# A change to a kernel

A Trainium2 kernel in raw Bass. Each change is traced through the code before it is run; then its result is given, and at the end why.

## The inputs

From the reference program:

~~~python
kernel_name = 'mk_cond_seq_d2_seqx_r4_5d115a'
~~~

The reference program's inputs, by name, type and shape:

~~~text
x: float32 [8, 256, 256]
cond_1024: float32 [8, 256]
fside_BxSx3_0: float32 [8, 256, 3]
L0_cond_norm1_w: float32 [256]
L0_cond_qkv_w: float32 [768, 256]
L0_cond_q_norm_w: float32 [16]
L0_cond_k_norm_w: float32 [16]
L0_cond_proj_w: float32 [256, 256]
L0_cond_proj_b: float32 [256]
L0_cond_norm2_w: float32 [256]
L0_cond_w1: float32 [682, 256]
L0_cond_w3: float32 [682, 256]
L0_cond_w2: float32 [256, 682]
L0_cond_ada_w: float32 [1536, 256]
L0_cond_ada_b: float32 [1536]
L1_cond_W_mod: float32 [256, 1536]
L1_cond_b_mod: float32 [1536]
L1_cond_W_qkv: float32 [256, 3072]
L1_cond_W_out: float32 [1024, 256]
L1_cond_b_out: float32 [256]
L1_cond_W1: float32 [256, 1024]
L1_cond_b1: float32 [1024]
L1_cond_W2: float32 [1024, 256]
L1_cond_b2: float32 [256]
~~~

## The kernel

This version passes the check below. Parts that the changes do not touch are left out, as marked.

~~~python
from contextlib import ExitStack
import math
import numpy as np
import concourse.bass as bass
from concourse import mybir
F32 = mybir.dt.float32
F32R = mybir.dt.float32r
ALU = mybir.AluOpType
ACT = mybir.ActivationFunctionType
AX = mybir.AxisListType
P = 128
NB = 8
# ... lines 13 to 15 left out
FT = D // P
HEADS = 16
UNITS = HEADS // 2
FF0 = 682
FF0P = 768
QK_ROWS = 64
LAYERS = [
    dict(dh=16, eps=1e-6, hid=FF0P // P, inner=256, qkv=768, scale=16 ** -0.5),
    dict(dh=64, eps=1e-5, hid=1024 // P, inner=1024, qkv=3072, scale=64 ** -0.5),
]
class Signal:
    def __init__(self, sem, per):
        self.sem, self.per = sem, per
    def wait(self, eng, b, k):
        v = b * self.per + k
        if isinstance(v, int) and v <= 0:
            return
        eng.wait_ge(self.sem, v)
def bcast(ap, axis, n):
    a = ap.unsqueeze(axis)
    shape = list(a.shape)
    shape[axis] = n
    return a.to_broadcast(shape)
def at(n, off):
    m = n + off
    return [] if isinstance(m, int) and not 0 <= m < NB else [m]
def unit_at(n, v):
# ... lines 43 to 63 stand in the diff
    return [(name, off) for name, off in pairs if at(n, off)]
def build_layer(nc, L, x_src, y_dst, w, scratch):
    cfg = LAYERS[L]
    DH, HID, INNER, QKV = cfg["dh"], cfg["hid"], cfg["inner"], cfg["qkv"]
    KO = INNER // P
    QS = 2
    NMOD = 6 * D
    ctx = ExitStack()
    with ctx:
        def sb(name, shape, dt=F32):
            return ctx.enter_context(nc.sbuf_tensor(f"{name}_{L}", shape, dt))
        def ps(name):
            return ctx.enter_context(nc.psum_tensor(f"{name}_{L}", [P, 512], F32))
        def sem(name):
            return ctx.enter_context(nc.semaphore(f"{name}_{L}"))
        shapes = dict(wqkv=[P, FT, QKV], wo=[P, KO, D], w1=[P, FT, HID * P], w2=[P, HID, D])
        if L == 0:
            shapes["w3"] = [P, FT, HID * P]
        hi = {k: sb(f"{k}_hi", s, F32R) for k, s in shapes.items()}
        lo = {k: sb(f"{k}_lo", s, F32R) for k, s in shapes.items()}
        CH = 1536
        chunks = []
        for k in ["wqkv", "wo", "w1", "w3", "w2"]:
            if k in shapes:
# ... lines 88 to 128 left out
        ahi = sb("ahi", [P, HID, NTOK], F32R)
        alo = sb("alo", [P, HID, NTOK], F32R)
# ... lines 131 to 144 left out
        else:
# ... lines 146 to 148 left out
            b1c = sb("b1c", [P, HID])
        T = [ps("T0"), ps("T1")]
# ... lines 151 to 177 left out
        sw_ok = sig("sw_ok", HID)
        ot_hi, ot_lo = sig("ot_hi", KO), sig("ot_lo", KO)
        pj_gated = sig("pj_gated", TT)
        a_full, a_hi, a_lo = sig("a_full", HID), sig("a_hi", HID), sig("a_lo", HID)
        if L == 1:
            x2b_ok = sig("x2b_ok", 1)
        if L == 0:
            sq_ok, hsum_ok, m2_ok = sig("sq_ok", TT), sig("hsum_ok", TT), sig("m2_ok", TT)
            qraw_ok, hss_ok, hr_ok, qn_ok, m1_ok, qf_ok = (
                sig("qraw_ok", TT), sig("hss_ok", TT), sig("hr_ok", TT), sig("qn_ok", TT), sig("m1_ok", TT), sig("qf_ok", TT))
            st_hi, st_lo, qkT_ok, tanh_ok = (
                sig("st_hi", 2 * TT), sig("st_lo", 2 * TT), sig("qkT_ok", 8), sig("tanh_ok", HID))
        else:
            qk_hi, qk_lo = sig("qk_hi", 8), sig("qk_lo", 8)
        last_read = {f"xnT{i}": (h_full, i + 1) for i in range(FT)}
        last_read |= {f"h2T{i}": (h2_full, i + 1) for i in range(FT)}
        last_read |= {f"pj{i}": (pj_gated, i + 1) for i in range(TT)}
        last_read |= {f"w2{i}": (w2_gated, i + 1) for i in range(TT)}
        v_order = [0, 1] if L == 0 else [0, 2, 1, 3]
        last_read |= {f"v{i}": (vs_ok if L == 0 else v_lo, j + 1) for j, i in enumerate(v_order)}
        if L == 0:
            last_read |= {f"qk{i}": (qraw_ok, i + 1) for i in range(TT)}
            last_read |= {f"qkT{i}": (qkT_ok, i + 1) for i in range(8)}
            last_read |= {f"hid{i}": (a_full, i + 1) for i in range(HID)}
            hh_read = vs_ok
# ... lines 203 to 209 stand in the diff
        assert per_body == len(DENSE[L]) and per_body % 2 == 0
        def uses_of(n):
            return uses[n if isinstance(n, int) else loop_from]
        def uses_before(n):
            if isinstance(n, int):
                return sum(len(uses[i]) for i in range(FIRST, n)), 0
            return sum(len(uses[i]) for i in range(FIRST, loop_from)), n - loop_from
        def bank_of(n, name):
            pos = [x for x, _ in uses_of(n)].index(name)
            return pos, (uses_before(n)[0] + pos) % 2
        def t_claim(eng, n, name):
            pos, bank = bank_of(n, name)
            before = [(n, x) for x in uses_of(n)[:pos]]
            m = n - 1
            while len(before) < 2 and not (isinstance(m, int) and m < FIRST):
                before = [(m, x) for x in uses_of(m)] + before
                m = m - 1
            if len(before) >= 2:
                body_, (former, off) = before[-2]
                s_, k = last_read[former]
                s_.wait(eng, body_ + off, k)
            return T[bank], t_full[bank]
        def t_read(eng, n, name):
            pos, bank = bank_of(n, name)
# ... lines 234 to 329 left out
        def _(pool):
# ... lines 331 to 352 left out
            def h_low(n):
                for ft in range(FT):
                    low(hlo[:, ft, :], hfull[:, ft, :], hhi[:, ft, :], h_lo, h_hi, n, ft + 1, hh_read, 0)
            def h2_low(b):
                for ft in range(FT):
                    low(h2lo[:, ft, :], h2full[:, ft, :], h2hi[:, ft, :], h2_lo, h2_hi, b, ft + 1, a_full, 0)
            def head_norm(n, t):
                power(hr[:, t, :], hss[:, t, :], hr_ok, hss_ok, n, t + 1)
            def cos_part(n, t):
                st_lo.wait(pool, n - 1, 2 * t + 2)
                qn_ok.wait(pool, n, t + 1)
                o4 = m1[:, t, :].rearrange("p (q h d) -> p q h d", q=2, h=HEADS)
                i4 = qn[:, t, :].rearrange("p (q h d) -> p q h d", q=2, h=HEADS)
                g.tensor_tensor(o4, i4, bcast(cs[:, t, 0, :, :], 2, HEADS), ALU.mult).then_inc(m1_ok.sem, 1)
            def a_low(b, i):
                if L == 0:
                    low(alo[:, i, :], afull[:, i % 2, :], ahi[:, i, :], a_lo, a_hi, b, i + 1, w2_gated, 0)
                else:
                    j = i // 2
                    if i % 2 == 0:
                        low(alo[:, i, :], afull[:, j % 2, 0:256], ahi[:, i, :], a_lo, a_hi, b, i + 1, w2_gated, 0)
                    else:
                        low(alo[:, i, :], afull[:, j % 2, 256:512], ahi[:, i, :], a_lo, a_hi, b, i + 1, w2_gated, 0)
            def norm1_n(n):
                power(rstd[:, :], msq[:, :], rstd1, ms1, n, 1)
            def norm2_b(b):
                power(rstd2[:, :], msq2[:, :], rs2, ms2, b, 1)
            def body(n):
# ... lines 381 to 386 stand in the diff
                        head_norm(f, 0)
                        head_norm(f, 1)
                        cos_part(f, 0)
                    for b in at(n, -1):
                        norm2_b(b)
                    for f in at(n, 1):
# ... lines 393 to 405 stand in the diff
                    for f in at(n, 1):
# ... lines 407 to 419 stand in the diff
        def _(act):
            a = nc.scalar
            if L == 0:
                act.wait_ge(trig_red, 1)
                a.activation(trig[:, :, :, :], ang[:, :, :, :], ACT.Sin).then_inc(trig_sin, 1)
            else:
                act.wait_ge(const_in, 16 * 5)
                a.activation(cact[:, :, :], cT[:, :, :], ACT.Tanh, scale=0.5).then_inc(mod_silu, 1)
            for n, (k, c, m) in enumerate(chunks):
                act.wait_ge(raw_in[n % 2], 16 * (n // 2 + 1))
                dst = hi[k][:, :, :].rearrange("p a b -> p (a b)")[:, c:c + m]
                a.copy(dst, raw[n % 2][:, 0:m]).then_inc(raw_hi, 1)
            def high(out, full, ok, full_ok, b, k, read, rk):
                read.wait(act, b, rk)
                full_ok.wait(act, b, k)
                a.copy(out, full).then_inc(ok.sem, 1)
            def h_high(n):
                for ft in range(FT):
                    high(hhi[:, ft, :], hfull[:, ft, :], h_hi, h_full, n, ft + 1, hh_read, 0)
            def h2_high(b):
                for ft in range(FT):
                    high(h2hi[:, ft, :], h2full[:, ft, :], h2_hi, h2_full, b, ft + 1, a_full, 0)
            def ot_high(n, i):
                av_full.wait(act, n, 4 * i + 4 if L == 0 else i + 1)
                pj_gated.wait(act, n, 0)
                if L == 0:
                    a.copy(othi[:, i, :], V[i % 2][:, 0:NTOK]).then_inc(ot_hi.sem, 1)
                else:
                    for hh in range(2):
                        r = slice(64 * hh, 64 * hh + 64)
                        ins = a.copy(othi[r, i, :], V[i % 2][r, 256 * hh:256 * hh + 256])
                    ins.then_inc(ot_hi.sem, 1)
# ... lines 452 to 455 left out
            def v_evac(n, b, i):
                bank = t_read(act, n, f"v{i}")
                if L == 0:
                    v_hi.wait(act, b, 0)
                    a.copy(vs[:, i, :], bank[:, 0:256]).then_inc(vs_ok.sem, 1)
                else:
                    av_full.wait(act, b - 1, 4 + 4 * (i % 2))
                    a.copy(vhi[:, i // 2, (i % 2) * 8:(i % 2) * 8 + 8, :].rearrange("p h d -> p (h d)"), bank[:, :]).then_inc(v_hi.sem, 1)
# ... lines 464 to 485 left out
            def qk_high(n, b, u):
                bank = t_read(act, n, f"qk{u}")
                s_full.wait(act, b, 2 * (u - QS + 1))
                a.copy(qkhi[:, u % QS, :], bank[:, :]).then_inc(qk_hi.sem, 1)
# ... lines 490 to 504 left out
            def hid_act(n, b, i):
                if L == 0:
                    bank = t_read(act, n, f"hid{i}")
                    a_full.wait(act, b, i - 1)
                    a.activation(th[:, i % 2, :], bank[:, 0:256], ACT.Tanh, scale=0.5).then_inc(tanh_ok.sem, 1)
                else:
                    bank = t_read(act, n, f"hid{i}")
                    a_lo.wait(act, b, 2 * i - 2)
                    for j in range(2):
                        ins = a.activation(afull[:, i % 2, 256 * j:256 * j + 256], bank[:, 256 * j:256 * j + 256],
                                           ACT.Gelu, bias=b1c[:, 2 * i + j:2 * i + j + 1])
                        ins.then_inc(a_full.sem, 1)
            def hid_high(b, i):
                a_full.wait(act, b, 2 * i + 2)
                w2_gated.wait(act, b, 0)
                for j in range(2):
                    ins = a.copy(ahi[:, 2 * i + j, :], afull[:, i % 2, 256 * j:256 * j + 256])
                    ins.then_inc(a_hi.sem, 1)
            def a_high(b, i):
                high(ahi[:, i, :], afull[:, i % 2, :], a_hi, a_full, b, i + 1, w2_gated, 0)
            def body(n):
                for u in range(UNITS):
                    if L == 0:
                        if u == 0:
                            for f in at(n, 1):
                                h_high(f)
                        if u == 1:
                            for f in at(n, 1):
                                qkv_raw(n, f, 0)
                                qkv_raw(n, f, 1)
                        if u == 2:
# ... lines 536 to 564 stand in the diff
                        if u == 0:
                            for b in at(n, -1):
                                ot_high(b, 1)
                            for m in at(n, 0):
                                v_place(m)
                        if u == 3:
                            for f in at(n, 1):
                                stack_high(f, 0)
                        if u == 4:
                            for f in at(n, 1):
                                stack_high(f, 1)
                        if u == 5:
                            for m in at(n, 0):
                                ot_high(m, 0)
# ... lines 579 to 611 stand in the diff
            v = nc.vector
            setup_steps = []
            def done(ins):
                ins.then_inc(mod_chain, 1)
                setup_steps.append(ins)
                dve.wait_ge(mod_chain, len(setup_steps))
            dve.wait_ge(s_ident, 2)
            if L == 0:
                dve.wait_ge(trig_in, 48)
                freq = [1.0, 0.01]
                a_v = ang[:, 1, :, :].rearrange("p n (a h) -> p n a h", h=2)
                for h in range(2):
                    done(v.tensor_scalar(a_v[:, :, :, h], pos[:, :, :], freq[h], None, ALU.mult))
                magic = 1.5 * 2 ** 23
                c1 = 6.28125
                c2 = round((2 * math.pi - c1) * 2 ** 21) / 2 ** 21
                c3 = 2 * math.pi - c1 - c2
                sa, ca, kt = ang[:, 1, :, :], ang[:, 0, :, :], kk[:, 0, :, :]
                done(v.tensor_scalar(kt, sa, 1 / (2 * math.pi), magic, ALU.mult, ALU.add))
                done(v.tensor_scalar(kt, kt, magic, None, ALU.subtract))
                for c in (c1, c2, c3):
                    done(v.scalar_tensor_tensor(out=sa, in0=kt, scalar=-c, in1=sa, op0=ALU.mult, op1=ALU.add))
                pi = 3.1415925
                done(v.tensor_scalar(sa, sa, pi, -pi, ALU.min, ALU.max))
# ... lines 636 to 710 left out
            def norm1_stats(n):
                x_loaded.wait(dve, n, 16)
                norm_stats(stat1, n, x_in, stat, aggr, msq[:, :], ms1)
            def norm1(n):
                rstd1.wait(dve, n, 1)
                h_full.wait(dve, n, 0)
                normed(xn, x_in, aggr, rstd, xn_ok)
            def norm2_stats(b):
                x2_ok.wait(dve, b, TT)
                norm_stats(stat2s, b, x2, stat2, aggr2, msq2[:, :], ms2)
            def norm2(b):
                rs2.wait(dve, b, 1)
                h2_full.wait(dve, b, 0)
                normed(xn2, x2, aggr2, rstd2, xn2_ok)
# ... lines 725 to 731 left out
            def ot_low(n, i):
                ot_hi.wait(dve, n, i + 1)
                pj_gated.wait(dve, n, 0)
                for r, c in [(slice(0, P), 0)] if L == 0 else [(slice(0, 64), 0), (slice(64, P), 256)]:
                    ins = v.tensor_tensor(otlo[r, i, :], V[i % 2][r, c:c + NTOK], othi[r, i, :].bitcast(F32), ALU.subtract)
                ins.then_inc(ot_lo.sem, 1)
            def residual1(n, b):
                par2.wait(dve, b, 32)
                xr_ok.wait(dve, b, 1)
                y_ok.wait(dve, b, 0)
                for t in range(TT):
                    bank = t_read(dve, n, f"pj{t}")
                    v.tensor_tensor(x2[:, t, :], bank[:, 0:D], gates1[:, 1, :], ALU.mult).then_inc(pj_gated.sem, 1)
                    pj_gated.wait(dve, b, t + 1)
                    v.tensor_tensor(x2[:, t, :], x2[:, t, :], xr[:, t, :], ALU.add).then_inc(x2_ok.sem, 1)
            def add_bias2(b):
                par3.wait(dve, b, 16)
                xn2_ok.wait(dve, b, TT)
                v.tensor_tensor(x2[:, :, :], x2[:, :, :], bcast(gates2[:, 1, :], 1, TT), ALU.add).then_inc(x2b_ok.sem, 1)
            def residual2(n, b, t):
                y_stored.wait(dve, b, 0)
                if L == 1:
                    x2b_ok.wait(dve, b, 1)
                par3.wait(dve, b, 16)
                bank = t_read(dve, n, f"w2{t}")
                v.tensor_tensor(yo[:, t, :], bank[:, 0:D], gates2[:, 0, :], ALU.mult).then_inc(w2_gated.sem, 1)
                w2_gated.wait(dve, b, t + 1)
                v.tensor_tensor(yo[:, t, :], yo[:, t, :], x2[:, t, :], ALU.add).then_inc(y_ok.sem, 1)
# ... lines 760 to 796 left out
            def qk_low(n, b, u):
                bank = T[bank_of(n, f"qk{u}")[1]]
                qk_hi.wait(dve, b, u + 1)
                s_full.wait(dve, b, 2 * (u - QS + 1))
                v.tensor_tensor(qklo[:, u % QS, :], bank[:, :], qkhi[:, u % QS, :].bitcast(F32), ALU.subtract).then_inc(qk_lo.sem, 1)
# ... lines 802 to 812 left out
                rd_ok.wait(dve, b, u + 1)
                for hh in range(2):
                    for t in range(TT):
                        x = pq[:, (2 * u + hh) % 4, t * 256:(t + 1) * 256]
                        ins = v.tensor_scalar(x, x, rinv[:, u % 2, hh, t:t + 1], None, ALU.mult)
                    ins.then_inc(pn_ok.sem, 1)
            def pt_low(b, u):
                av_full.wait(dve, b, u)
                for hh in range(2):
                    p_hi.wait(dve, b, 2 * u + hh + 1)
                    v.tensor_tensor(pt[1][:, hh, :], PB[hh][:, :], pt[0][:, hh, :].bitcast(F32), ALU.subtract).then_inc(p_lo.sem, 1)
            def v_low(n, b, i):
                bank = T[bank_of(n, f"v{i}")[1]]
                v_hi.wait(dve, b, v_order.index(i) + 1)
                av_full.wait(dve, b - 1, 4 + 4 * (i % 2))
                sl = lambda x: x[:, i // 2, (i % 2) * 8:(i % 2) * 8 + 8, :].rearrange("p h d -> p (h d)")
                v.tensor_tensor(sl(vlo), bank[:, :], sl(vhi).bitcast(F32), ALU.subtract).then_inc(v_lo.sem, 1)
            def body(n):
                for u in range(UNITS):
                    if L == 0:
                        if u == 0:
                            for f in at(n, 1):
                                par1.wait(dve, f, par1.per)
                                modulated(n - 1, f, "xnT", hfull, ab1, h_full, h_hi, h_lo)
# ... lines 837 to 859 stand in the diff
                        maxima(m, v_)
                    for m, v_ in unit_at(n, u + 1):
                        normalise(m, v_)
# ... lines 863 to 870 stand in the diff
                                head_squares(f, 1)
                        if u == 2:
                            for b in at(n, -1):
                                residual1(n, b)
                                norm2_stats(b)
# ... lines 876 to 886 stand in the diff
                                head_add(f, 1)
# ... lines 888 to 932 stand in the diff
                    tanh_ok.wait(dve, b, j + 1)
                    v.scalar_tensor_tensor(out=t1[:, j % 2, :], in0=th[:, j % 2, :], scalar=1.0, in1=bank[:, 0:256],
                                           op0=ALU.add, op1=ALU.mult).then_inc(sw_ok.sem, 1)
                for j in (i, i + 1):
                    bank = T[bank_of(n, f"hid{j}")[1]]
                    sw_ok.wait(dve, b, j + 1)
                    a_lo.wait(dve, b, j - 1)
                    v.scalar_tensor_tensor(out=afull[:, j % 2, :], in0=bank[:, 256:512], scalar=0.5, in1=t1[:, j % 2, :],
                                           op0=ALU.mult, op1=ALU.mult).then_inc(a_full.sem, 1)
            bodies(dve, body)
        @block.tensor
        def _(pe):
            mm = nc.tensor.matmul
            pe.wait_ge(mod_silu, 2)
            pe.wait_ge(s_ident, 2)
            for h in range(2):
                pe.wait_ge(mod_in[h], 16)
                for j in range(2):
                    bank = (T, S)[h][j]
                    modw = raw[h].rearrange("p (k n) -> p k n", k=FT)
                    for k in range(FT):
                        ins = mm(bank[0:NB, 0:384], cact[:, k, :], modw[:, k, j * 384:(j + 1) * 384], start=(k == 0), stop=(k == FT - 1))
                ins.then_inc(mod_mm, 1)
# ... lines 956 to 981 left out
            def qk0(n, b, t):
                h_lo.wait(pe, b, FT)
                h_hi.wait(pe, b, FT)
                bank, full = t_claim(pe, n, f"qk{t}")
                tok_major(bank, (hhi, hlo), wp["wqkv"], t, 0, 512, FT).then_inc(full, 1)
            def values(n, b, i):
                h_lo.wait(pe, b, FT)
                h_hi.wait(pe, b, FT)
                bank, full = t_claim(pe, n, f"v{i}")
                t, c, m = (i, 512, 256) if L == 0 else (i // 2, 2048 + 512 * (i % 2), 512)
                tok_major(bank, (hhi, hlo), wp["wqkv"], t, c, c + m, FT).then_inc(full, 1)
            def qk1(n, b, u):
                h_lo.wait(pe, b, FT)
                h_hi.wait(pe, b, FT)
                bank, full = t_claim(pe, n, f"qk{u}")
                for q in range(2):
                    c = q * 1024 + u * P
                    for k in range(FT):
                        ins = split_mm(bank[:, q * 256:(q + 1) * 256], [x[:, k, c:c + P] for x in wp["wqkv"]],
                                       [x[:, k, :] for x in (hhi, hlo)], k == 0, k == FT - 1)
                ins.then_inc(full, 1)
# ... lines 1003 to 1008 left out
            def hidden(n, b, tiles_):
                h2_lo.wait(pe, b, FT)
                h2_hi.wait(pe, b, FT)
                for i in tiles_:
                    bank, full = t_claim(pe, n, f"hid{i}")
                    for j in range(2):
                        ws, c = (wp["w3" if j else "w1"], i * P) if L == 0 else (wp["w1"], (2 * i + j) * P)
                        for k in range(FT):
                            ins = split_mm(bank[:, j * 256:(j + 1) * 256], [x[:, k, c:c + P] for x in ws],
                                           [x[:, k, :] for x in (h2hi, h2lo)], k == 0, k == FT - 1)
                    ins.then_inc(full, 1)
            def down(n, b, t):
                a_lo.wait(pe, b, HID)
                a_hi.wait(pe, b, HID)
                bank, full = t_claim(pe, n, f"w2{t}")
                tok_major(bank, (ahi, alo), wp["w2"], t, 0, D, HID).then_inc(full, 1)
            def qkT0(n, b, i):
# ... lines 1026 to 1041 left out
            def scores(n, u):
                if L == 0:
                    qkT_ok.wait(pe, n, 4 if u < 4 else 8)
                else:
                    qk_lo.wait(pe, n, u + 1)
# ... lines 1047 to 1057 left out
                    for kt in range(TT):
                        for t in range(TT):
                            ins = nc.tensor.transpose(PB[hh][:, kt * 256 + t * P:kt * 256 + (t + 1) * P],
                                                      pq[:, (2 * u + hh) % 4, t * 256 + kt * P:t * 256 + (kt + 1) * P], ident[:, :])
                    ins.then_inc(p_full.sem, 1)
            def weigh(n, u):
                v_ok.wait(pe, n, 2 if L == 0 or u < 4 else 4)
                if L == 0:
                    ot_lo.wait(pe, n - 1, 1 + u // 4)
                else:
                    ot_lo.wait(pe, n, u - 1)
                for hh in range(2):
                    p_ok.wait(pe, n, 2 * u + hh + 1)
                    h = 2 * u + hh
                    for kt in range(TT):
                        ks = slice(kt * 256, (kt + 1) * 256)
                        if L == 0:
                            r = 32 * (u % 4)
                            ins = mm(V[u // 4][r:r + 32, 0:NTOK], vz[:, kt, h, :], pt[0][:, hh, ks], start=(hh + kt == 0), stop=(hh + kt == 2))
                        else:
                            out = V[u % 2][:, 256 * hh:256 * hh + 256]
                            ins = split_mm(out, [x[:, kt, 2 * u:2 * u + 2, :].rearrange("p h d -> p (h d)") for x in (vhi, vlo)], [x[:, hh, ks] for x in pt], kt == 0, kt == TT - 1)
                ins.then_inc(av_full.sem, 1)
            def body(n):
# ... lines 1082 to 1147 stand in the diff
    y = out.rearrange("b (t p) d -> b p t d", p=P)
    mid = nc.dram_tensor("tokens_between", [NB, NTOK, D], F32, kind="Internal").ap().rearrange("b (t p) d -> b p t d", p=P)
    layers = []
    for L, names in enumerate([
        dict(wqkv="qkvT0", wo="projT0", w1="w1T0", w3="w3T0", w2="w2T0", wmod="adaT0"),
        dict(wqkv="W_qkv", wo="W_out", w1="W1", w2="W2", wmod="W_mod"),
    ]):
        w = {k: ins[v] for k, v in names.items()}
        w["cT"] = ins["cT"].rearrange("p (k b) -> p k b", k=FT)
        layers.append(w)
    layers[0] |= dict(bmod=ins["ada_b"], bo=ins["proj_b"], n1=ins["norm1"], n2=ins["norm2"], pos=ins["pos"],
                      qn=ins["q_norm"], kn=ins["k_norm"])
    layers[1] |= dict(bmod=ins["b_mod"], bo=ins["b_out"], b2=ins["b2"], b1=ins["b1"])
    for L in range(2):
        gates = nc.dram_tensor(f"gates{L}", [NB, 4 * D], F32, kind="Internal").ap()
        scratch = dict(gates=gates, g3=gates[:, D:4 * D])
        build_layer(nc, L, (x, mid)[L], (mid, y)[L], layers[L], scratch)
def kernel(**inputs):
    import numpy as _np
    import concourse.bacc as _bacc
    from concourse import mybir as _mybir
    from concourse.bass_utils import run_bass_kernel_spmd as _run
    def arr(name):
        return _np.asarray(inputs[name])
# ... lines 1172 to 1178 left out
    host = dict(
# ... lines 1180 to 1186 left out
        norm1=arr(L0 + "norm1_w").reshape(FT, P).T, norm2=arr(L0 + "norm2_w").reshape(FT, P).T,
# ... lines 1188 to 1201 left out
~~~

## The check

Each version is built for the chip and then run in the instruction-level simulator with its race detector on. The run must end, and the outputs must be finite and agree with the reference within bounds. A version can fail by a data race, a semaphore race, a deadlock, NaN or inf, wrong values, a read of memory that it has not written, or a refusal by the build. The simulator fills memory that was never written with NaN and refuses most reads of bytes that still belong to an earlier tile. The race detector takes semaphore waits and drains, with what follows from them, as order. Queue order serves between TensorE's matmuls and transposes, except in the row-tile case below; on another engine it does not order a compute instruction's write after an earlier compute instruction's read, whatever the distance. It also counts as data races, when nothing orders them, two engines on one PSUM bank and 32-partition quadrant, reads included; two matmuls from different row tiles of one tiling mode into one bank and quadrant; and two Pool instructions in which different Q7 cores both read or both write the same 16 partitions, the cores being counted from each operand's start partition. A wait on an engine's compute instruction covers its earlier compute instructions. Most reads of SBUF or PSUM bytes last written under another tensor's name are refused, padding included.

## Change 1, to the kernel above

~~~diff
--- before.py
+++ after.py
@@ -43,21 +43,20 @@
     return [(m, v % UNITS) for m in at(n, v // UNITS)]
 FIRST, LOOP, LAST = -2, [(3, NB - 2), (3, NB - 1)], NB + 1
 DENSE = [
-    ["w20 -2", "w21 -2", "qk0 +1", "qk1 +1",
-     "v0 +1", "v1 +1", "pj0 -1", "pj1 -1",
+    ["qk0 +1", "qk1 +1",
+     "w20 -2", "w21 -2", "v0 +1", "v1 +1", "pj0 -1", "pj1 -1",
      "h2T0 -1", "h2T1 -1",
-     "hid0 -1", "hid1 -1",
-     "qkT0 +1", "qkT1 +1", "qkT2 +1", "qkT3 +1", "hid2 -1", "hid3 -1",
-     "hid4 -1", "hid5 -1",
-     "qkT4 +1", "qkT5 +1", "qkT6 +1", "qkT7 +1", "xnT0 +2", "xnT1 +2"],
-    ["qk3 +0", "w20 -2", "v1 +0",
-     "qk4 +0", "w21 -2", "pj0 -1", "pj1 -1",
-     "qk5 +0", "v3 +0",
-     "qk6 +0", "xnT0 +1", "xnT1 +1", "h2T0 -1", "h2T1 -1",
-     "qk7 +0", "hid0 -1",
-     "qk0 +1", "hid1 -1",
-     "qk1 +1", "v0 +1", "hid2 -1",
-     "qk2 +1", "v2 +1", "hid3 -1"],
+     "qkT0 +1", "qkT1 +1", "qkT2 +1", "qkT3 +1", "hid0 -1", "hid1 -1",
+     "hid2 -1", "hid3 -1",
+     "qkT4 +1", "qkT5 +1", "qkT6 +1", "qkT7 +1", "xnT0 +2", "xnT1 +2", "hid4 -1", "hid5 -1"],
+    ["qk3 +0", "v1 +0", "v3 +0",
+     "qk4 +0", "w20 -2", "w21 -2",
+     "qk5 +0", "pj0 -1", "pj1 -1",
+     "qk6 +0", "xnT0 +1", "xnT1 +1",
+     "qk7 +0", "h2T0 -1", "h2T1 -1",
+     "qk0 +1", "v0 +1",
+     "qk1 +1", "hid0 -1", "hid1 -1",
+     "qk2 +1", "v2 +1", "hid2 -1", "hid3 -1"],
 ]
 def dense_uses(L, n):
     pairs = [(x.split()[0], int(x.split()[1])) for x in DENSE[L]]
@@ -203,7 +202,7 @@
         else:
             last_read |= {f"qk{i}": (qk_lo, i + 1) for i in range(UNITS)}
             last_read |= {f"hid{i}": (a_full, 2 * i + 2) for i in range(HID // 2)}
-            hh_read = qk_lo
+            hh_read = qk_hi
         loop_from, loop_to = LOOP[L]
         uses = {n: dense_uses(L, n) for n in range(FIRST, LAST + 1)}
         per_body = len(uses[loop_from])
@@ -381,6 +380,9 @@
                 if L == 0:
                     for f in at(n, 1):
                         h_low(f)
+                    for d in at(n, -2):
+                        a_low(d, 4)
+                        a_low(d, 5)
                     for b in at(n, -1):
                         residual(b)
                     for f in at(n, 1):
@@ -393,13 +395,16 @@
                         cos_part(f, 1)
                     for b in at(n, -1):
                         h2_low(b)
-                        for i in range(HID):
-                            a_low(b, i)
-                    for g_ in at(n, 2):
-                        norm1_n(g_)
+                        a_low(b, 0)
+                        a_low(b, 1)
+                    for e in at(n, 2):
+                        norm1_n(e)
+                    for b in at(n, -1):
+                        a_low(b, 2)
+                        a_low(b, 3)
                 else:
                     for d in at(n, -2):
-                        for i in range(HID - 2, HID):
+                        for i in range(4, 8):
                             a_low(d, i)
                     for b in at(n, -1):
                         residual(b)
@@ -407,13 +412,11 @@
                         norm1_n(f)
                     for b in at(n, -1):
                         norm2_b(b)
-                        h2_low(b)
-                        for i in range(2):
-                            a_low(b, i)
                     for f in at(n, 1):
                         h_low(f)
                     for b in at(n, -1):
-                        for i in range(2, HID - 2):
+                        h2_low(b)
+                        for i in range(4):
                             a_low(b, i)
             bodies(pool, body)
         @block.scalar
@@ -536,29 +539,39 @@
                             for f in at(n, 1):
                                 v_evac(n, f, 0)
                                 v_evac(n, f, 1)
-                        if u == 4:
+                        if u == 5:
                             for b in at(n, -1):
                                 h2_high(b)
-                        if u in (5, 6, 7):
-                            for b in at(n, -1):
-                                hid_act(n, b, 2 * u - 10)
-                                hid_act(n, b, 2 * u - 9)
+                        if u == 0:
+                            for d in at(n, -2):
+                                hid_act(n - 1, d, 4)
+                                hid_act(n - 1, d, 5)
+                        if u >= 6:
+                            for b in at(n, -1):
+                                hid_act(n, b, 2 * u - 12)
+                                hid_act(n, b, 2 * u - 11)
                     else:
                         if u != 2:
                             for m, v_ in unit_at(n, u - 2):
+                                if u == 3:
+                                    ot_high(m, 0)
                                 ot_high(m, v_)
                         if u == 0:
                             for d in at(n, -2):
+                                hid_act(n - 1, d, 2)
                                 hid_act(n - 1, d, 3)
-                                hid_high(d, 3)
-                        if u == 5:
-                            for f in at(n, 1):
-                                h_high(f)
-                        if u in (5, 6, 7):
-                            for b in at(n, -1):
-                                hid_act(n, b, u - 5)
+                        if u == 7:
+                            for b in at(n, -1):
+                                hid_act(n, b, 0)
+                                hid_act(n, b, 1)
                     for m, v_ in unit_at(n, u + 2):
                         exps(m, v_)
+                    if L == 1:
+                        for m, v_ in unit_at(n, u + 3):
+                            qk_high(n, m, v_)
+                        if u == 4:
+                            for f in at(n, 1):
+                                h_high(f)
                     for m, v_ in unit_at(n, u):
                         pt_high(m, v_)
                     if L == 0:
@@ -579,33 +592,37 @@
                             for f in at(n, 1):
                                 for i in range(4):
                                     qkT_evac(n, f, i)
-                        if u in (5, 6, 7):
-                            for b in at(n, -1):
-                                a_high(b, 2 * u - 10)
-                                a_high(b, 2 * u - 9)
+                        if u == 0:
+                            for d in at(n, -2):
+                                a_high(d, 4)
+                                a_high(d, 5)
+                        if u >= 6:
+                            for b in at(n, -1):
+                                a_high(b, 2 * u - 12)
+                                a_high(b, 2 * u - 11)
                         if u == 7:
                             for f in at(n, 1):
                                 for i in range(4, 8):
                                     qkT_evac(n, f, i)
                     else:
-                        if u in (5, 6, 7):
-                            for b in at(n, -1):
-                                hid_high(b, u - 5)
-                        if u == 4:
-                            for b in at(n, -1):
-                                h2_high(b)
-                        for m, v_ in unit_at(n, u + 3):
-                            qk_high(n, m, v_)
                         if u == 0:
+                            for d in at(n, -2):
+                                hid_high(d, 2)
+                                hid_high(d, 3)
                             for m in at(n, 0):
                                 v_evac(n, m, 1)
-                        if u == 2:
-                            for m in at(n, 0):
                                 v_evac(n, m, 3)
-                                ot_high(m, 0)
-                        if u >= 6:
-                            for f in at(n, 1):
-                                v_evac(n, f, 2 * u - 12)
+                        if u == 5:
+                            for b in at(n, -1):
+                                h2_high(b)
+                            for f in at(n, 1):
+                                v_evac(n, f, 0)
+                        if u == 7:
+                            for b in at(n, -1):
+                                hid_high(b, 0)
+                                hid_high(b, 1)
+                            for f in at(n, 1):
+                                v_evac(n, f, 2)
             bodies(act, body)
         @block.vector
         def _(dve):
@@ -837,23 +854,33 @@
                         if u == 1:
                             for b in at(n, -1):
                                 ot_low(b, 1)
-                        if u == 4:
+                        if u == 2:
+                            for d in at(n, -2):
+                                residual2(n, d, 0)
+                                residual2(n, d, 1)
+                        if u == 5:
                             for b in at(n, -1):
                                 modulated(n, b, "h2T", h2full, ab2, h2_full, h2_hi, h2_lo)
-                        if u == 5:
                             for f in at(n, 1):
                                 stack_low(f, 1)
                     else:
                         if u != 2:
                             for m, v_ in unit_at(n, u - 2):
+                                if u == 3:
+                                    ot_low(m, 0)
                                 ot_low(m, v_)
-                        if u == 1:
+                        if u == 2:
                             for d in at(n, -2):
                                 residual2(n, d, 0)
+                                residual2(n, d, 1)
+                        if u == 3:
+                            for b in at(n, -1):
+                                residual1(n, b)
                         if u == 4:
                             for f in at(n, 1):
                                 par1.wait(dve, f, par1.per)
                                 modulated(n, f, "xnT", hfull, ab1, h_full, h_hi, h_lo)
+                        if u == 5:
                             for b in at(n, -1):
                                 modulated(n, b, "h2T", h2full, ab2, h2_full, h2_hi, h2_lo)
                     for m, v_ in unit_at(n, u + 2):
@@ -863,8 +890,7 @@
                     if L == 0:
                         if u == 0:
                             for d in at(n, -2):
-                                residual2(n, d, 0)
-                                residual2(n, d, 1)
+                                swiglu(n - 1, d, 4)
                         if u == 1:
                             for f in at(n, 1):
                                 head_squares(f, 0)
@@ -876,11 +902,11 @@
                             for f in at(n, 1):
                                 head_rotate(f, 0)
                         if u == 3:
-                            for b in at(n, -1):
-                                norm2(b)
                             for f in at(n, 1):
                                 head_add(f, 0)
                                 head_rotate(f, 1)
+                            for b in at(n, -1):
+                                norm2(b)
                         if u == 4:
                             for f in at(n, 1):
                                 stack_low(f, 0)
@@ -888,45 +914,43 @@
                         if u == 5:
                             for m in at(n, 0):
                                 ot_low(m, 0)
-                        if u in (5, 6, 7):
-                            for b in at(n, -1):
-                                swiglu(n, b, 2 * u - 10)
+                        if u >= 6:
+                            for b in at(n, -1):
+                                swiglu(n, b, 2 * u - 12)
                         if u == 6:
-                            for g in at(n, 2):
-                                norm1_stats(g)
+                            for e in at(n, 2):
+                                norm1_stats(e)
                         if u == 7:
-                            for g in at(n, 2):
-                                norm1(g)
+                            for e in at(n, 2):
+                                norm1(e)
                     else:
+                        for m, v_ in unit_at(n, u + 3):
+                            qk_low(n, m, v_)
                         for m, v_ in unit_at(n, u):
                             pt_low(m, v_)
-                        if u == 1:
-                            for d in at(n, -2):
-                                residual2(n, d, 1)
-                            for f in at(n, 1):
-                                norm1_stats(f)
-                        if u == 2:
-                            for b in at(n, -1):
-                                residual1(n, b)
-                                norm2_stats(b)
-                            for f in at(n, 1):
-                                norm1(f)
-                        if u == 3:
-                            for b in at(n, -1):
-                                norm2(b)
-                                add_bias2(b)
-                        for m, v_ in unit_at(n, u + 3):
-                            qk_low(n, m, v_)
                         if u == 0:
                             for m in at(n, 0):
                                 v_low(n, m, 1)
+                                v_low(n, m, 3)
+                        if u == 1:
+                            for f in at(n, 1):
+                                norm1_stats(f)
                         if u == 2:
-                            for m in at(n, 0):
-                                v_low(n, m, 3)
-                                ot_low(m, 0)
-                        if u >= 6:
-                            for f in at(n, 1):
-                                v_low(n, f, 2 * u - 12)
+                            for f in at(n, 1):
+                                norm1(f)
+                        if u == 3:
+                            for b in at(n, -1):
+                                norm2_stats(b)
+                        if u == 4:
+                            for b in at(n, -1):
+                                norm2(b)
+                                add_bias2(b)
+                        if u == 5:
+                            for f in at(n, 1):
+                                v_low(n, f, 0)
+                        if u == 7:
+                            for f in at(n, 1):
+                                v_low(n, f, 2)
             def swiglu(n, b, i):
                 for j in (i, i + 1):
                     bank = T[bank_of(n, f"hid{j}")[1]]
@@ -1082,66 +1106,70 @@
                 for u in range(UNITS):
                     for m, v_ in unit_at(n, u + 2):
                         scores(m, v_)
+                    if L == 1:
+                        for m, v_ in unit_at(n, u + 3):
+                            qk1(n, m, v_)
                     for m, v_ in unit_at(n, u - 1):
                         weigh(m, v_)
                     for m, v_ in unit_at(n, u):
                         transposes(m, v_)
                     if L == 0:
                         if u == 0:
+                            for f in at(n, 1):
+                                qk0(n, f, 0)
+                                qk0(n, f, 1)
+                        if u == 1:
                             for d in at(n, -2):
                                 down(n, d, 0)
                                 down(n, d, 1)
                             for f in at(n, 1):
-                                qk0(n, f, 0)
-                                qk0(n, f, 1)
-                        if u == 1:
-                            for f in at(n, 1):
                                 values(n, f, 0)
                                 values(n, f, 1)
                             for b in at(n, -1):
                                 project(n, b)
-                        if u == 3:
+                        if u == 4:
                             for b in at(n, -1):
                                 xnT(n, "h2T", xn2, xn2_ok, b)
                         if u == 5:
                             for f in at(n, 1):
                                 for i in range(4):
                                     qkT0(n, f, i)
-                        if u in (4, 5, 6):
-                            for b in at(n, -1):
-                                hidden(n, b, (2 * u - 8, 2 * u - 7))
                         if u == 7:
                             for f in at(n, 1):
                                 for i in range(4, 8):
                                     qkT0(n, f, i)
                             for g in at(n, 2):
                                 xnT(n, "xnT", xn, xn_ok, g)
+                        if u >= 5:
+                            for b in at(n, -1):
+                                hidden(n, b, (2 * u - 10, 2 * u - 9))
                     else:
-                        for m, v_ in unit_at(n, u + 3):
-                            qk1(n, m, v_)
-                        if u in (0, 1):
-                            for d in at(n, -2):
-                                down(n, d, u)
                         if u == 0:
                             for m in at(n, 0):
                                 values(n, m, 1)
+                                values(n, m, 3)
                         if u == 1:
+                            for d in at(n, -2):
+                                down(n, d, 0)
+                                down(n, d, 1)
+                        if u == 2:
                             for b in at(n, -1):
                                 project(n, b)
-                        if u == 2:
-                            for m in at(n, 0):
-                                values(n, m, 3)
                         if u == 3:
                             for f in at(n, 1):
                                 xnT(n, "xnT", xn, xn_ok, f)
+                        if u == 4:
                             for b in at(n, -1):
                                 xnT(n, "h2T", xn2, xn2_ok, b)
+                        if u == 5:
+                            for f in at(n, 1):
+                                values(n, f, 0)
+                        if u == 7:
+                            for f in at(n, 1):
+                                values(n, f, 2)
                         if u >= 6:
-                            for f in at(n, 1):
-                                values(n, f, 2 * u - 12)
-                        if u >= 4:
-                            for b in at(n, -1):
-                                hidden(n, b, (u - 4,))
+                            for b in at(n, -1):
+                                hidden(n, b, (2 * u - 12, 2 * u - 11))
             bodies(pe, body)
 def build(nc, ins, out):
     x = ins["x"].rearrange("b (t p) d -> b p t d", p=P)
~~~

### Trace

1. Hunks in order.
 - DENSE tables: new order of uses of the two PSUM banks T[0], T[1], for both layers.
 - `hh_read`, layer 1: from `qk_lo` to `qk_hi`; guards hhi/hlo.
 - Pool body: a_low(4), a_low(5) of layer 0 go to the next body; layer 1 orders h_low before h2_low and defers a_low 4..7.
 - Act body: layer 0 h2_high to u=5, hid_act/a_high to u=6, 7 and next u=0; layer 1 ot_high(0) to u=3, qk_high before pt_high, h_high to u=4, hid_act at u=7 and next u=0, v_evac moved.
 - DVE body: layer 0 residual2 to u=2, h2T modulate to u=5, swiglu shifted, norm2 after head_add; layer 1 ot_low(0) to u=3, residual2 to u=2, residual1 to u=3, h2T modulate to u=5, qk_low before pt_low.
 - PE body: matching moves of qk, w2, pj, h2T, hid, v.

2. Does the PE order match DENSE? Layer 0: u=0 qk0 qk1; u=1 w20 w21 v0 v1 pj0 pj1; u=4 h2T; u=5 qkT0..3 hid0 hid1; u=6 hid2 hid3; u=7 qkT4..7 xnT0 xnT1 hid4 hid5. That is the list, 26 entries. Layer 1: u=0 qk3 v1 v3; u=1 qk4 w20 w21; u=2 qk5 pj0 pj1; u=3 qk6 xnT0 xnT1; u=4 qk7 h2T0 h2T1; u=5 qk0 v0; u=6 qk1 hid0 hid1; u=7 qk2 v2 hid2 hid3. That is 24 entries. Both are even, so `per_body % 2 == 0` holds and the banks agree.

3. Are calls with `n - 1` sound? `hid_act(n - 1, d, 4)` runs only for n>=2. At n=2, d=0, and uses[1] holds hid at -1, which is batch 0. At n=9, d=7, and uses[8] holds batch 7. In the loop `uses_of` takes uses[3], which equals a full body 2. The lookup resolves.

4. Layer 0, hid4 wrapping round. hid4 claims the bank of xnT0, whose last read is `h_full` of batch n+2, made by `modulated(n - 1, f, "xnT", ...)` at DVE u=0 of the next body. That modulate precedes any DVE wait on the next body's scores, so PE is released. Then qk0 claims hid4's bank and needs a_full 5, from `swiglu(n - 1, d, 4)` at DVE u=0. Before it, DVE needs maxima(2), whose scores PE issues ahead of qk0. swiglu's `a_lo.wait(dve, b, j - 1)` needs a_lo 4 for j=5, which is Pool's a_low(b, 3) at the end of the earlier body. Its a_hi comes from a_high(2), a_high(3) at Act u=7. No cycle shows here.

5. Layer 0, u=1: v0 claims w20's bank and waits w2_gated 1, which DVE now gives at u=2. DVE u=1 needs scores(3) only, issued before; w20 and w21 both precede v0. Act reads v at u=2 ahead of exps, which frees pj0. Then residual1 has `y_ok.wait(dve, b, 0)`, met by the residual2 calls at the start of the same u=2. The chain runs through. The sync queue's body is left out, so its place for the y store cannot be traced.

6. `hh_read = qk_hi`: h_high(f) writes hhi after qk_hi reaches 8f, thus after qk7 of batch f-1 was evacuated. qk7 at u=4 is the last matmul that reads hhi for that batch, since v1 and v3 are at u=0 and TensorE matmuls complete in program order, which the Trainium skill states on its TensorE page. Act does qk_high(7) at u=4 just before h_high, and Pool has the same wait. The overwrite is ordered.

7. Layer 1, qk3 at u=0 claims hid2's bank (two uses back: hid2, hid3). Its last read is a_full 6, from `hid_act(n - 1, d, 2)` at Act u=0. Before that, Act does ot_high(n-1, 6), needing av_full 7, from weigh(6) at PE u=7 of the body before. hid_act(2) needs a_lo 2, given by Pool's a_low 0..1. This is met.

8. Layer 1, ot of unit 0 moves to u=3. The accumulator side: weigh(2) at PE u=3 waits `ot_lo.wait(pe, n, u - 1)`, here 8n+1, so ot_low(n, 0) must come by DVE u=3. In position, it does. But ot_high and ot_low carry a second wait: `pj_gated.wait(dve, n, 0)`. With `sig("pj_gated", TT)` and `v = b * self.per + k`, this is pj_gated >= 2n (TT=2). The question is who brings it to 2n, and whether that comes earlier on the same engine.

9. The only increments of pj_gated are in residual1: `.then_inc(pj_gated.sem, 1)` for t=0, 1, so two for each batch. A value of 2n needs residual1 of batch n-1. In body n that is `for b in at(n, -1): residual1(n, b)`, now under `if u == 3`. On the DVE queue the code at u=3 is first
 `if u == 3: ot_low(m, 0)` then `ot_low(m, v_)`,
 and only afterwards `if u == 3: ... residual1(n, b)`.
 Before the change residual1 stood in u=2 ahead of `ot_low(m, 0)` in the same u=2, so the count was there.

10. By hand, layer 1. Body n=0, u=3: unit_at(0, 1) gives m=0, v=1. ot_low(0, 0) waits pj_gated 0, which `wait` skips; at(0, -1) is empty. It runs. Body n=1, u=3: m=1. ot_low(1, 0) first waits ot_hi >= 8+1 = 9, then pj_gated >= 2. So far pj_gated is 0, since batch 0's project is issued at PE body 1 u=2 and its residual1 stands after this wait. On Act, ot_high(1, 0) at u=3 also waits pj_gated >= 2, so ot_hi stays at 8 and DVE already stops at the first wait. DVE waits for Act, and Act waits for DVE's own later instruction. Even with ot_hi given, DVE's own wait for 2 stands in front of its only increments.

11. Can anything reorder past it? These are raw engine queues with explicit `wait_ge`, and the Trainium skill's PSUM page calls the VectorE queue strict FIFO. No other engine increments pj_gated. Body 1 lies before loop_from=3 and after FIRST=-2, so it is always met, on every schedule.

12. Remaining places. v_low(0), v_low(2) at u=5, 7 wait av_full of the former batch at 4 and 4 in `4 + 4 * (i % 2)`, reached by PE u=4. v1 and v3 at u=0 wait av_full 8 of the former batch, reached by weigh(7), which PE issues at u=0 ahead of values. h2T at u=4 follows residual1 and norm2 on DVE u=3, 4, and PE never gets its xn2 in body 1.

13. Weighing: no data race was found in the printed parts, and layer 0 appears to run. In layer 1, batch 1, Act and DVE wait for pj_gated 2 in front of the sole instruction that raises it. PE then stalls at weigh(2), and the rest follow. The forecast is a deadlock.

Verdict before the run: it deadlocks (chance of passing: 3 in 100).

### Result

The version deadlocked.

~~~text
DeadlockException: Deadlock detected!
simulate(): machine quiescent with 32 timeline(s) still parked — deadlock:
  core 0 I-10793: parked on SemWait { wait: SyncWait { sync_type: semaphore, id: 239, ant_name: Some("pj_gated_1"), wait_mode: sem_ge_imm, wait_value: Some(1), wait_reg: None }, receive_overhead_ns: 29 }
  core 0 I-6722: parked on SemWait { wait: SyncWait { sync_type: semaphore, id: 213, ant_name: Some("h2_full_1"), wait_mode: sem_ge_imm, wait_value: Some(2), wait_reg: None }, receive_overhead_ns: 0 }
  core 0 I-6852: parked on SemWait { wait: SyncWait { sync_type: semaphore, id: 207, ant_name: Some("ms2_1"), wait_mode: sem_ge_imm, wait_value: Some(1), wait_reg: None }, receive_overhead_ns: 35 }
  core 0 I-7359: parked on SemWait { wait: SyncWait { sync_type: semaphore, id: 239, 
~~~

## Trying a fix

Steps 9 and 10 found it. `pj_gated_1` at 1 fits PE's claim of qk6 in body 1, ahead of `weigh(2)`; `ms2_1` at 1 is Pool's `norm2_b(0)`; `h2_full_1` at 2 is likely the unprinted sync queue. Layer 1's `residual1` must precede `ot_low(m, 0)`.

~~~diff
--- before.py
+++ after.py
@@ -865,4 +865,7 @@
                                 stack_low(f, 1)
                     else:
+                        if u == 3:
+                            for b in at(n, -1):
+                                residual1(n, b)
                         if u != 2:
                             for m, v_ in unit_at(n, u - 2):
@@ -874,7 +877,4 @@
                                 residual2(n, d, 0)
                                 residual2(n, d, 1)
-                        if u == 3:
-                            for b in at(n, -1):
-                                residual1(n, b)
                         if u == 4:
                             for f in at(n, 1):
~~~

`project` at PE u=2 needs `qk_low(5)` and both `residual2` calls, all earlier on DVE, so `residual1` can raise `pj_gated` to 2n before Act and DVE wait for it. `residual1` still follows the last reads of `x2`. The other printed claims of layer 1 resolve by hand. The left-out sync body is the main risk: its load order may hide a second cycle. Chance of passing: 85 in 100.

The patched version passed the check.

The pass confirms that the new place of `residual1` ends the deadlock and that no second fault shows in the simulator; the patched version was not run on a chip. The patch cures the fault and keeps every other move of the change. By hand, a call at the very end of DVE's `u == 2` would give the same order on its queue. Naming the sync queue for `h2_full_1`, and the forecast's risk there, were guesses at left-out lines. The body of `project` is left out too, so the forecast's list of what it needs covers only its bank claims.

## Why change 1 failed

The rule that decides the case is that an in-order queue cannot pass its own wait. It rests on the code's `wait_ge` calls and on the strict FIFO that the Trainium skill's PSUM page gives for VectorE and ScalarE. Before the change, `residual1` stood ahead of `ot_low(m, 0)` in the same `u == 2`, which protected both waits. A chip would hang too (not run).

The trace in hindsight. The deciding steps are 9 and 10, and they hold.

Step 13 is false in "PE then stalls at weigh(2)". At `u == 3` PE's body issues `qk1(n, m, v_)` before `weigh(m, v_)`, so PE stops at qk6's claim of pj0's bank. Its "Act and DVE wait for pj_gated 2" is inexact as well: DVE stops one wait earlier, at `ot_hi` 9, as step 10 has it.

Step 5 is too narrow in "DVE u=1 needs scores(3) only": in layer 0 that block also holds `ot_low(b, 1)`, which waits for Act's `ot_high(b, 1)` and so for weigh(7). PE issues weigh(7) at `u == 0`, so the step's conclusion stands.

Step 5 also left the sync queue's y store open because its body is left out. The patched version leaves that part of the order as it was, and its pass shows no hang there in the simulator.

To carry over. When an instruction block moves later on an in-order queue, list every semaphore it increments and check that no wait now ahead of it on its own queue needs those counts, either directly or through work on another engine that stands behind a wait for them.
